# A change to a kernel

A Trainium2 kernel in raw Bass. Each change is traced through the code before it is run; then its result is given, and at the end why.

## The inputs

From the reference program:

~~~python
kernel_name = 'mk_decoder_postln_d1_seqx_r4_8f1ff5'
~~~

The reference program's inputs, by name, type and shape:

~~~text
x: float32 [32, 256, 256]
ctx_1024: float32 [32, 256, 256]
mask_BxS2_bk1: bool [32, 256]
L0_attn_ln1_w: float32 [4, 256]
L0_attn_conv_w: float32 [4, 256, 4]
L0_attn_conv_b: float32 [4, 256]
L0_attn_wi: float32 [4, 4, 64, 64]
L0_attn_wf: float32 [4, 4, 64, 64]
L0_attn_wz: float32 [4, 4, 64, 64]
L0_attn_wo: float32 [4, 4, 64, 64]
L0_attn_rker: float32 [4, 4, 64, 4, 64]
L0_attn_cell_b: float32 [4, 4, 4, 64]
L0_attn_gn_w: float32 [4, 256]
L0_attn_ln2_w: float32 [4, 256]
L0_attn_ff_up: float32 [4, 256, 672]
L0_attn_ff_down: float32 [4, 336, 256]
L0_attn_post_w: float32 [256]
L0_xattn_Wq: float32 [256, 1024]
L0_xattn_Wkv: float32 [256, 2048]
L0_xattn_Wo: float32 [1024, 256]
L0_xattn_bo: float32 [256]
L0_ffn_w_gate: float32 [1024, 256]
L0_ffn_w_up: float32 [1024, 256]
L0_ffn_w_down: float32 [256, 1024]
~~~

## The kernel

This version passes the check below. Parts that the changes do not touch are left out, as marked.

~~~python
from contextlib import ExitStack
import concourse.bass as bass
from concourse import mybir
F32 = mybir.dt.float32
F16 = mybir.dt.float16
BF16 = mybir.dt.bfloat16
U8 = mybir.dt.uint8
U32 = mybir.dt.uint32
ACT = mybir.ActivationFunctionType
ALU = mybir.AluOpType
AX_X = mybir.AxisListType.X
P = 128
B, S, D = 32, 256, 256
LAYERS, DH, TAPS, UP = 4, 64, 4, 336
HEADS = D // DH
HALF = D // P
GATES = 4
# ... lines 18 to 26 left out
XRING, NRING, MRING, ORING = 6, 4, 4, 4
# ... lines 28 to 44 left out
def carried(nc, ctx, a):
    def sb(name, shape, dt=F32):
        return ctx.enter_context(nc.sbuf_tensor(name, shape, dt))
    k = {"gate": sb("gate", [P, QT, FF]), "hidden": sb("hidden_f32", [P, QT, FF]), "scores": sb("scores", [P, SHARED, 2 * S]),
# ... lines 49 to 56 left out
    for n in range(HALF):
        for c in range(0, INNER, 512):
            at = n * INNER + c
            pieces.append((flat(k["gate"][:])[:, at:at + 512], a["wq"][:, n, c:c + 512]))
# ... lines 61 to 80 left out
def slstm(nc, ctx, a, x4, pieces):
# ... lines 82 to 85 left out
    bank = ctx.enter_context(nc.psum_tensor("banks", [P, 8, 512], F32))
    UPG, UPV, FD, CV = 4, 5, 6, 7
    wg = sb("gate_weights", [P, LAYERS, HALF, GATES, DH])
    rk = sb("recurrent_weights", [P, LAYERS, HALF, GATES, DH])
# ... lines 90 to 121 left out
    ls = sb("log_normaliser", [P, D])
    v = sb("log_normaliser_minus_i", [P, D])
    fb = sb("softplus_logs", [P, D])
    sf = sb("softplus_of_minus_f", [P, D])
    dl = sb("minus_decay_logit", [P, D])
# ... lines 127 to 129 left out
    stat2, stat1 = sb("bn_stats_ln2", [P, 6]), sb("bn_stats_ln1", [P, 6])
    moments = sb("moments", [P, 18])
    head_stat, mv2, mv1 = moments[:, 0:12].rearrange("p (n k) -> p n k", k=6), moments[:, 13:15], moments[:, 16:18]
# ... lines 133 to 137 left out
    xm = sb("after_cell", [P, MRING, D])
# ... lines 139 to 142 left out
    xnt = sb("normed_features", [P, NRING, HALF, P])
# ... lines 144 to 150 left out
    xnt_ready, xmt_ready, ht_ready, hidt_ready = (sem("normed_transposed"), sem("after_cell_transposed"), sem("h_transposed"),
                                                  sem("hidden_transposed"))
    rec_done, cen_ready = sem("recurrence_done"), sem("centred_ready")
    g_done, up_done, down_done = sem("gate_rows_done"), sem("up_done"), sem("down_done")
    xnt_copied, xmt_copied, ht_copied, hidt_copied = (sem("normed_copied"), sem("after_cell_copied"), sem("h_copied"),
                                                      sem("hidden_copied"))
    growth_exp, growth_log, f_exp, f_log = sem("growth_exp"), sem("growth_log"), sem("f_exp"), sem("f_log")
    log_rstd_done, rstd_done = sem("log_rstd_done"), sem("rstd_done")
    z_done, td_done, o_done, gelu_done, ct_done = (sem("tanh_z_done"), sem("tanh_d_done"), sem("tanh_o_done"),
                                                  sem("gelu_done"), sem("tanh_conv_done"))
    hid_done, grown, ls_done, v_done, sf_done, d_ready = (sem("hid_done"), sem("growth_done"), sem("normaliser_done"),
                                                         sem("minus_i_done"), sem("softplus_done"), sem("decay_ready"))
    gn_stat, ln2_stat, ln2_mv, ln1_stat, ln1_mv = [sem(n) for n in (
        "gn_stat", "ln2_stat", "ln2_mean_var", "ln1_stat", "ln1_mean_var")]
    yn_done, xm_done, xn_done, cell_added, cell_scaled, ratio_done, h_done, xs_done, xo_done = [sem(n) for n in (
# ... lines 166 to 170 left out
    def gates_of(j):
        q = 2 * (j % 2)
        return bank[:, q:q + 2, :].rearrange("p r (n g d) -> p r n g d", n=HALF, g=GATES)
    def gate(j, g):
        return gates_of(j).rearrange("p r n g d -> p (r n) g d")[:, :, g, :]
# ... lines 176 to 178 left out
    def reach(engine, semaphore, count):
        if count > 0:
            engine.wait_ge(semaphore, count)
# ... lines 182 to 185 left out
    def heads(ap):
        return ap.rearrange("p (h d) -> p h d", h=HEADS)
# ... lines 188 to 191 left out
    with nc.Block() as block:
        @block.sync
        def _(sy):
            for dst, src in ((wg, a["gate_w"]), (rk, a["rker"]), (up, a["ff_up"]), (down, a["ff_down"]), (conv_w, a["conv_w"]), (conv_b, a["conv_b"]),
# ... lines 196 to 198 left out
            sy.dma_start(xr[group(0), 0, :], a["x"][0]).then_inc(first_x, DMA)
            sy.wait_ge(bias_made, 10)
            sy.dma_start(bias[64:64 + 3 * LAYERS, 512:BIAS], bias[0:3 * LAYERS, 512:BIAS]).then_inc(bias_moved, DMA)
            sy.dma_start(pick16[64:64 + 3 * LAYERS, :], pick16[0:3 * LAYERS, :]).then_inc(bias_moved, DMA)
            sy.wait_ge(first_x, DMA)
            def row(rows_, j):
                return rows_[j:j + 1].rearrange("o b d -> b (o d)")
            for j in range(STEPS):
                reach(sy, xm_done, j - 1)
                reach(sy, x_loaded, DMA * j)
                sy.dma_start(xr[group(0), (j + 1) % XRING, :], row(a["x"], j + 1)).then_inc(x_loaded, DMA)
                sy.wait_ge(xo_done, j + 1)
                reach(sy, x_moved, DMA * j)
                reach(sy, x_stored, DMA * j)
                sy.dma_start(xr[32:128, (j + 1) % XRING, :], xo[0:96, j % ORING, :]).then_inc(x_moved, DMA)
                sy.dma_start(row(x4, j), xo[96:128, j % ORING, :]).then_inc(x_stored, DMA)
                if 0 <= j - FIRST_PIECE < len(pieces):
                    dst, src, done = pieces[j - FIRST_PIECE]
                    sy.dma_start(dst, src).then_inc(done, DMA)
            sy.wait_ge(x_loaded, STEPS * DMA)
            sy.wait_ge(x_moved, STEPS * DMA)
            sy.wait_ge(x_stored, STEPS * DMA)
        @block.tensor
        def _(pe):
            def transposes(b, at, src, done):
                for n in range(HALF):
                    mm = nc.tensor.transpose(bank[:, b, at + n * P:at + (n + 1) * P], src[:, n * P:(n + 1) * P], ident[:])
                mm.then_inc(done, 1)
            def by_head(j, w, src, g0, g1):
                for n in range(HALF):
                    for l in range(LAYERS):
                        for odd in range(2):
                            r = slice(DH * odd, DH * odd + DH)
                            at = n * GATES * DH
                            mm = nc.tensor.matmul(bank[group(l), 2 * (j % 2) + odd, at + g0 * DH:at + g1 * DH], src[r, n, group(l)],
                                                  w[r, l, n, g0:g1, :].rearrange("p g d -> p (g d)"), start=False, stop=True,
                                                  skip_group_check=True)
                return mm
            def add_bias(j):
                for l in range(LAYERS):
                    for odd in range(2):
                        r = slice(DH * odd, DH * odd + DH)
                        mm = nc.tensor.matmul(bank[group(l), 2 * (j % 2) + odd, :], pick16[r, group(l)], bias[r, 512 * odd:512 * odd + 512],
                                              start=True, stop=False, skip_group_check=True)
                return mm
            def centred():
                for n in range(HALF):
                    for l in range(LAYERS):
                        for odd in range(2):
                            r = slice(DH * odd, DH * odd + DH)
                            at = UP + n * DH
                            mm = nc.tensor.matmul(bank[group(l), UPG + odd, at:at + DH], ht[r, n, group(l)], gnc[r, l, n, :],
                                                  start=n == 0, stop=True, skip_group_check=True)
                return mm
            def feed_up(b, at):
                for n in range(HALF):
                    for l in range(LAYERS):
                        mm = nc.tensor.matmul(bank[group(l), b, 0:UP], xmt[:, n, group(l)], up[:, l, n, at:at + UP], start=n == 0,
                                              stop=n == HALF - 1, skip_group_check=True)
                return mm
            def feed_down():
                for i in range(UTILES):
                    for l in range(LAYERS):
                        mm = nc.tensor.matmul(bank[group(l), FD, 0:D], hidt[:, i, group(l)], down[:, l, i, :],
                                              start=i == 0, stop=i == UTILES - 1, skip_group_check=True)
                return mm
            def hidden_features(j):
                for i in range(UTILES):
                    mm = nc.tensor.transpose(hidden_of(j)[:, i, :], hid[:, i * UT:(i + 1) * UT], ident[:])
                return mm
            pe.wait_ge(w_step, UP_SCALED)
            for l in range(LAYERS):
                for m in range(2):
                    for n in range(HALF):
                        mm = nc.tensor.matmul(bank[:, 2 * l + m, 0:UP], mean_w[:], up[:, l, n, m * UP:(m + 1) * UP], start=n == 0,
                                              stop=n == HALF - 1)
            mm.then_inc(up_means, 1)
            pe.wait_ge(w_ready, 1)
            pe.wait_ge(const_made, 4)
            pe.wait_ge(bias_moved, 2 * DMA)
# ... lines 279 to 288 stand in the diff
                by_head(j, wg, xst, 0, 2)
# ... lines 290 to 295 stand in the diff
                pe.wait_ge(xmt_copied, j + 1)
# ... lines 297 to 306 stand in the diff
            def copy(dst, src, scale=1.0):
                return nc.scalar.activation(dst, src, ACT.Copy, scale=scale)
            def both(ap):
                return ap.rearrange("p n t -> p (n t)")
            nc.scalar.preload_act_table(ACT.Gelu)
# ... lines 312 to 319 stand in the diff
                nc.scalar.activation(ct[:], part[:, j % 2, 0], ACT.Tanh).then_inc(ct_done, 1)
                reach(act, g_done, j)
                reach(act, rstd_done, j)
                nc.scalar.activation(gl[:], bank[:, UPG, 0:UP], ACT.Gelu, scale=rs2).then_inc(gelu_done, 1)
                nc.scalar.preload_act_table_set(LOG_EXP)
# ... lines 325 to 338 stand in the diff
                nc.scalar.activation(rstd[:], lrs[:], ACT.Exp, scale=-0.5).then_inc(rstd_done, 1)
                act.wait_ge(rec_done, j + 1)
                nc.scalar.activation(heads(fb[:]), gate(j, 1), ACT.Exp).then_inc(f_exp, 1)
                copy(both(xmt[:]), bank[:, CV, D:]).then_inc(xmt_copied, 1)
                act.wait_ge(f_exp, j + 1)
                nc.scalar.activation(fb[:], fb[:], ACT.Ln, bias=1.0).then_inc(f_log, 1)
                nc.scalar.preload_act_table(ACT.Gelu)
            act.wait_ge(f_log, STEPS)
        @block.vector
        def _(dve):
            n = 0
            for buf, val in ((xr, 0.0), (h, 0.0), (half_r, 0.0), (ls, NEVER), (dl, 0.0), (xm, 0.0), (xst, 0.0), (prod, 0.0), (hid, 0.0),
                             (hidt, 0.0), (xnt, 0.0), (xmt, 0.0), (gl, 0.0), (xn, 0.0), (stat2, 0.0), (rstd, 0.0), (eps, EPS), (bias, 0.0), (pick16, 0.0),
                             (mean_w, 1.0 / D), (begun, 0.25 * H_SCALE), (never, 0.0)):
                nc.vector.memset(buf[:], val).then_inc(w_step, 1)
                n += 1
            dve.wait_ge(w_step, n)
            for l in range(LAYERS):
                nc.vector.memset(begun[group(l), 0:LAG * l + LEAD + 1], 0.0).then_inc(w_step, 1)
                nc.vector.memset(never[group(l), 0:LAG * l + LEAD + 1], NEVER).then_inc(w_step, 1)
                n += 2
            nc.vector.bn_stats(stat2[:], xm[:, 0]).then_inc(w_step, 1)
            n += 1
            dve.wait_ge(w_step, n)
            dve.sem_inc(zeroed, 1)
            dve.wait_ge(w_loaded, DMA * LOADS)
            for l in range(LAYERS):
                for m in range(HALF):
                    nc.vector.tensor_scalar(up[:, l, m, :], up[:, l, m, :], ln2[:, l, m:m + 1], None, ALU.mult).then_inc(w_step, 1)
                    n += 1
            assert n == UP_SCALED, n
            dve.wait_ge(const_made, 4)
            for l in range(LAYERS):
                for m in range(HALF):
                    w_ = wg[:, l, m, 2:4, :].rearrange("p g d -> p (g d)")
                    nc.vector.tensor_scalar(w_, w_, ln1[:, l, m:m + 1], None, ALU.mult).then_inc(w_step, 1)
            nc.vector.scalar_tensor_tensor(out=conv_w[:], in0=conv_w[:], scalar=0.5, in1=ln1[:][:, :, :, None].broadcast_to(
                [P, LAYERS, HALF, TAPS]), op0=ALU.mult, op1=ALU.mult).then_inc(w_step, 1)
            for w_ in (wg, rk):
                f_ = w_[:].rearrange("p l h g d -> p (l h) g d")[:, :, 1, :]
                nc.vector.tensor_scalar(f_, f_, -1.0, None, ALU.mult).then_inc(w_step, 1)
            for r in (0, 64):
                nc.vector.tensor_scalar(centre[r:r + DH, :], ident[r:r + DH, r:r + DH], -1.0 / DH, None, ALU.add).then_inc(w_step, 1)
            n += LAYERS * HALF + 5
            dve.wait_ge(w_step, n)
            nc.vector.tensor_tensor(gnc[:].rearrange("p l n d -> p (l n) d"), gnc[:].rearrange("p l n d -> p (l n) d"),
                                    centre[:, None, :].broadcast_to([P, LAYERS * HALF, DH]), ALU.mult).then_inc(w_step, 1)
            n += 1
            for k in range(TAPS):
                w_ = conv_w[:, :, :, TAPS - 1 - k].rearrange("p l n -> p n l")
                nc.vector.tensor_copy(taps[:, k], w_[:, :, :, None].broadcast_to([P, HALF, LAYERS, B])).then_inc(w_step, 1)
            for turn_ in range(2):
                for k in range(TAPS + 1):
                    b_ = conv_b[:].rearrange("p l n -> p n l")
                    nc.vector.tensor_scalar(part[:, turn_, k].rearrange("p (n l b) -> p n l b", n=HALF, l=LAYERS),
                                            b_[:, :, :, None].broadcast_to([P, HALF, LAYERS, B]), 0.5, None, ALU.mult).then_inc(w_step, 1)
            n += TAPS + 2 * (TAPS + 1)
            f_ = rows[:, 0:1024].rearrange("p (h g d) -> p h g d", h=HEADS, g=GATES)[:, :, 1, :]
            nc.vector.tensor_scalar(f_, f_, -1.0, None, ALU.mult).then_inc(bias_made, 1)
            nc.vector.tensor_reduce(part_of[:], which[:].rearrange("p g k -> p k g"), AX_X, ALU.add).then_inc(bias_made, 1)
            dve.wait_ge(bias_made, 2)
            nc.vector.tensor_scalar(rows_hi[:], rows[:], ROW_SCALE, None, ALU.mult).then_inc(bias_made, 1)
            dve.wait_ge(bias_made, 3)
            nc.vector.scalar_tensor_tensor(out=rows_rest[:], in0=rows[:], scalar=ROW_SCALE, in1=rows_hi[:], op0=ALU.mult,
                                           op1=ALU.subtract).then_inc(bias_made, 1)
            dve.wait_ge(bias_made, 4)
            nc.vector.tensor_copy(rows_mid[:], rows_rest[:]).then_inc(bias_made, 1)
            dve.wait_ge(bias_made, 5)
            nc.vector.tensor_tensor(rows_lo[:], rows_rest[:], rows_mid[:], ALU.subtract).then_inc(bias_made, 1)
            nc.vector.tensor_scalar(bias[0:3 * LAYERS], rows_hi[:], part_of[:, 0:1], None, ALU.mult).then_inc(bias_made, 1)
            dve.wait_ge(bias_made, 7)
            nc.vector.scalar_tensor_tensor(out=bias[0:3 * LAYERS], in0=rows_mid[:], scalar=part_of[:, 1:2], in1=bias[0:3 * LAYERS], op0=ALU.mult,
                                           op1=ALU.add).then_inc(bias_made, 1)
            dve.wait_ge(bias_made, 8)
            nc.vector.scalar_tensor_tensor(out=bias[0:3 * LAYERS], in0=rows_lo[:], scalar=part_of[:, 2:3], in1=bias[0:3 * LAYERS], op0=ALU.mult,
                                           op1=ALU.add).then_inc(bias_made, 1)
            nc.vector.tensor_scalar(pick16[0:3 * LAYERS], pick[:], 1.0 / ROW_SCALE, None, ALU.mult).then_inc(bias_made, 1)
            dve.wait_ge(up_means, 1)
            for l in range(LAYERS):
                for m in range(HALF):
                    w_ = up[:, l, m, :].rearrange("p (k n) -> p k n", k=2)
                    nc.vector.tensor_tensor(w_, w_, bank[:, 2 * l:2 * l + 2, 0:UP], ALU.subtract).then_inc(w_step, 1)
                    n += 1
            dve.wait_ge(w_step, n)
            for b in (UPG, UPV):
                nc.vector.memset(bank[:, b, :], 0.0).then_inc(w_step, 1)
                n += 1
            dve.wait_ge(w_step, n)
            dve.wait_ge(bias_made, 10)
            dve.sem_inc(w_ready, 1)
            dve.wait_ge(first_gates, 1)
# ... lines 430 to 450 stand in the diff
                reach(dve, up_done, j)
                dve.wait_ge(gelu_done, j + 1)
                nc.vector.scalar_tensor_tensor(out=hid[:], in0=bank[:, UPV, 0:UP], scalar=rs2, in1=gl[:], op0=ALU.mult,
                                               op1=ALU.mult).then_inc(hid_done, 1)
                dve.wait_ge(ct_done, j + 1)
                nc.vector.scalar_tensor_tensor(out=xst[:].rearrange("p n t -> p (n t)"), in0=ct[:], scalar=1.0, in1=part[:, j % 2, 0],
                                               op0=ALU.add, op1=ALU.mult).then_inc(xs_done, 1)
# ... lines 458 to 468 stand in the diff
                dve.wait_ge(grown, j + 1)
                dve.wait_ge(hidt_copied, j + 1)
                if j < STARTED:
                    nc.vector.scalar_tensor_tensor(out=heads(ls[:]), in0=heads(sp[:]), scalar=never[:, j:j + 1], in1=gate(j - 1, 0),
                                                   op0=ALU.add, op1=ALU.add).then_inc(ls_done, 1)
                else:
                    nc.vector.tensor_tensor(heads(ls[:]), heads(sp[:]), gate(j - 1, 0), ALU.add).then_inc(ls_done, 1)
                dve.wait_ge(rstd_done, j + 1)
                nc.vector.tensor_scalar(by_half(xn[:], "r n d"), by_half(xr[:, j % XRING, :], "r n d", False), mv1[:, 0:1], rs1,
                                        ALU.subtract, ALU.mult).then_inc(xn_done, 1)
                dve.wait_ge(cen_ready, j + 1)
                for r in range(2):
                    for n in range(HALF):
                        at = slice(r * P + n * DH, r * P + n * DH + DH)
                        add = nc.vector.scalar_tensor_tensor(out=xm[:, j % MRING, at], in0=bank[:, UPG + r, UP + n * DH:UP + n * DH + DH],
# ... lines 484 to 503 stand in the diff
            nc.gpsimd.memset(ones[:], 1.0).then_inc(made, 1)
            nc.gpsimd.memset(onesr[:], 1.0).then_inc(made, 1)
            pool.wait_ge(made, 2)
            nc.gpsimd.affine_select(out=ident[:], in_=ones[:], compare_op=ALU.is_equal, fill=0.0, base=0,
                                    pattern=[[1, P]], channel_multiplier=-1).then_inc(const_made, 1)
            nc.gpsimd.affine_select(out=which[:], in_=onesr[:, 0:3 * LAYERS].rearrange("p (g k) -> p g k", k=3), compare_op=ALU.is_equal, fill=0.0,
                                    base=0, pattern=[[3, LAYERS], [1, 3]], channel_multiplier=-1).then_inc(const_made, 1)
            nc.gpsimd.affine_select(out=pick[:].rearrange("p (g b) -> p g b", b=B), in_=onesr[:].rearrange("p (g b) -> p g b", b=B),
                                    compare_op=ALU.is_ge, fill=0.0, base=0, pattern=[[-3, LAYERS], [0, B]],
                                    channel_multiplier=1).then_inc(const_made, 1)
            pool.wait_ge(const_made, 3)
            nc.gpsimd.affine_select(out=pick[:].rearrange("p (g b) -> p g b", b=B), in_=pick[:].rearrange("p (g b) -> p g b", b=B),
                                    compare_op=ALU.is_ge, fill=0.0, base=2, pattern=[[3, LAYERS], [0, B]],
                                    channel_multiplier=-1).then_inc(const_made, 1)
            pool.wait_ge(w_ready, 1)
            def products(i, n, j):
                return nc.gpsimd.tensor_tensor(prod[:, i:i + n], xnt[:, j % NRING].rearrange("p n t -> p (n t)")[:, None, :].broadcast_to(
                    [P, n, HALF * P]), taps[:, i:i + n].rearrange("p k n l b -> p k (n l b)"), ALU.mult)
            for j in range(STEPS):
                new, old = part[:, j % 2], part[:, (j + 1) % 2]
                reach(pool, xnt_copied, j)
                reach(pool, conv_done, j)
                products(0, 1, j - 1).then_inc(taps_first, 1)
                products(1, 1, j - 1).then_inc(taps_second, 1)
                reach(pool, sum2_done, j)
                pool.wait_ge(taps_second, j + 1)
                nc.gpsimd.tensor_tensor(new[:, 0:2], prod[:, 0:2], old[:, 1:3], ALU.add).then_inc(conv_done, 1)
                products(2, 2, j - 1).then_inc(taps_rest, 1)
                pool.wait_ge(taps_rest, j + 1)
                nc.gpsimd.tensor_tensor(new[:, 3], prod[:, 3], new[:, 4], ALU.add).then_inc(sum3_done, 1)
                nc.gpsimd.tensor_tensor(new[:, 2], prod[:, 2], old[:, 3], ALU.add).then_inc(sum2_done, 1)
            pool.wait_ge(sum2_done, STEPS)
            pool.wait_ge(sum3_done, STEPS)
def attend_and_feed(nc, ctx, a, x4, out, kept):
    def sb(name, shape, dt=F32):
        return ctx.enter_context(nc.sbuf_tensor(name, shape, dt))
    def sem(name):
        return ctx.enter_context(nc.semaphore(name))
    SLOTS = 2
    QT = S // P
    RING, QUADS = 8, AHEADS // 4
    SCORES, UBANKS, OUTB, FFB = 3, 5, 5, 6
    AV, DEN = SCORES, SCORES + 1
    QUARTERS, ROUNDS = 4, 4
    SPLIT, UNITS = 2 * QUARTERS, 3 * QUARTERS
    W_SCALE = 16.0
    S_SCALE = SCALE / W_SCALE ** 2
    bank = ctx.enter_context(nc.psum_tensor("banks2", [P, 8, 512], F32))
    w_hi = sb("qkv_weights_hi", [P, 3, HALF, INNER], F16)
    w_lo = sb("qkv_weights_lo", [P, 3, HALF, INNER], F16)
    wo_hi, wo_lo = sb("wo_hi", [P, APAIRS, D], F16), sb("wo_lo", [P, APAIRS, D], F16)
    gate, hf, pr, psum, xt, cb, ff_raw, post, bo, mask_words = [kept[n] for n in (
        "gate", "hidden", "scores", "sums", "x", "context", "ff", "post", "bo", "mask")]
    ff_t = sb("ff_ternary", [P, 3, HALF * FF], BF16)
    ff_part = sb("ff_abs_sums", [P, 3])
    ff_mean = sb("ff_mean_abs", [P, 3])
    ff_half, ff_minus_half = sb("ff_half_mean", [P, 3]), sb("ff_minus_half_mean", [P, 3])
    mask_u8 = mask_words[:].bitcast(U8).rearrange("p (k b) -> p k b", k=KT)
    top = sb("score_top", [P, KT, B])
    onesf = sb("ones_f32", [P, P])
    identf = sb("identity_f32", [P, P])
    onesb = sb("ones_bf16", [P, P], BF16)
    identb = sb("identity_bf16", [P, P], BF16)
    eps = sb("eps2", [P, 1])
    x4t = sb("layers_out", [P, SLOTS, QT, D])
    x1 = sb("x1_tokens", [P, QT, D])
    x1b = sb("x1_plus_bo", [P, SLOTS, QT, D])
    pstat, pmv, plr, prs = (sb("x1_bn_stats", [P, QT, 6]), sb("x1_mean_var", [P, QT, 2]), sb("x1_log_rstd", [P, QT]),
                            sb("x1_rstd", [P, QT]))
    xc_hi = sb("batch_inputs_hi", [P, SLOTS, 2, HALF, S], F16)
    xc_lo = sb("batch_inputs_lo", [P, SLOTS, 2, HALF, S], F16)
    q_hi, q_lo = sb("q_hi", [P, APAIRS, S], F16), sb("q_lo", [P, APAIRS, S], F16)
    k_hi, k_lo = sb("k_hi", [P, APAIRS, S], F16), sb("k_lo", [P, APAIRS, S], F16)
    v = sb("v_tokens", [P, KT, AHEADS, ADH])
    ones32 = sb("ones_for_sums", [P, 32])
    den = sb("denominator_log", [P, 2, S])
    ot = sb("attended", [P, 2, 2, S])
    ot_hi, ot_lo = sb("attended_hi", [P, APAIRS, S], F16), sb("attended_lo", [P, APAIRS, S], F16)
    xa = sb("x_plus_attended", [P, QT, D])
    x2 = sb("x2", [P, QT, D])
    stat = sb("bn_stats", [P, QT, 6])
# ... lines 585 to 609 left out
    unit_ready, hi_done, lo_done, v_done = sem("unit_ready"), sem("unit_hi_done"), sem("unit_lo_done"), sem("v_done")
# ... lines 611 to 618 left out
    down_ready, z_done, zmv_done, zrstd_step, res_done = (sem("down_ready"), sem("z_done"), sem("zmv_done"),
                                                          sem("zrstd_step"), sem("res_done"))
    w_raw = [gate[:].rearrange("p a n -> p (a n)"), hf[:].rearrange("p a n -> p (a n)"),
# ... lines 622 to 641 left out
    with nc.Block() as block:
# ... lines 643 to 671 left out
        def _(pool):
            def context_split(n):
# ... lines 674 to 679 left out
                nc.gpsimd.tensor_tensor(xc_lo[:, i, 1], cb[:, i], xc_hi[:, i, 1], ALU.subtract).then_inc(in_split, 1)
# ... lines 681 to 690 left out
            def attended_lo(j, q):
                pool.wait_ge(ot_hi_done, QUADS * j + q + 1)
                nc.gpsimd.tensor_tensor(ot_lo[:, 2 * q:2 * q + 2, :], ot[:, q % 2], ot_hi[:, 2 * q:2 * q + 2, :],
                                        ALU.subtract).then_inc(ot_split, 1)
# ... lines 695 to 721 left out
        def _(pe):
            def unit(j, u):
# ... lines 724 to 730 left out
                if u >= SPLIT + 2:
                    pe.wait_ge(v_done, QUARTERS * j + u - SPLIT - 1)
                elif u >= UBANKS and (j > 0 or u != SPLIT + 1):
                    pe.wait_ge(lo_done, SPLIT * j + u - UBANKS + 1)
                elif j == 0 and u == UBANKS - 1:
                    pe.wait_ge(v_done, QUARTERS)
# ... lines 737 to 789 left out
            def attend(j, q, half):
                n = QUADS * j + q
                if half == 0:
                    pe.wait_ge(exp_done, 4 * (n + 1))
                    if q == 0:
                        pe.wait_ge(v_done, QUARTERS * (j + 1))
# ... lines 796 to 825 left out
            def feed_in(j, r):
# ... lines 827 to 831 left out
                if r == 0 and j > 0:
                    pe.wait_ge(z_done, QT * j)
# ... lines 834 to 919 left out
        def _(act):
# ... lines 921 to 933 left out
            def silu(j, r):
                tt, c = r // 2, r % 2
                act.wait_ge(gu_ready, ROUNDS * j + r + 1)
                nc.scalar.activation(gate[:, tt, c * 512:(c + 1) * 512], bank[:, FFB, :], ACT.Silu,
# ... lines 938 to 943 left out
            def unit_hi(j, u):
# ... lines 945 to 949 left out
                else:
                    kt, c = divmod(u - SPLIT, 2)
                    nc.scalar.activation(v[:, kt, 8 * c:8 * c + 8, :].rearrange("p i d -> p (i d)"), bank[:, unit_bank(u), :],
                                         ACT.Copy).then_inc(v_done, 1)
# ... lines 954 to 1049 left out
        def _(dve):
# ... lines 1051 to 1058 left out
            def mean_var(j, src, src_done, done, stat_, mv_):
                for tt in range(QT):
                    dve.wait_ge(src_done, QT * j + tt + 1)
                    nc.vector.bn_stats(stat_[:, tt, :], src[:, tt, :]).then_inc(done, 1)
                for tt in range(QT):
                    dve.wait_ge(done, 2 * QT * j + tt + 1)
                    nc.vector.bn_aggr(mv_[:, tt, :], stat_[:, tt, :]).then_inc(done, 1)
            def normalise(j, dst, src, step, done, mv_, rstd_):
                dve.wait_ge(step, 2 * j + 2)
                for tt in range(QT):
                    nc.vector.tensor_scalar(dst[:, tt, :], src[:, tt, :], mv_[:, tt, 0:1], rstd_[:, tt:tt + 1], ALU.subtract,
# ... lines 1070 to 1106 left out
            def h_round_up(j, tt):
                round_up(tt, hf, gate, hquant_step, QUANT_H * j + ROUNDS + 3)
            def h_round_down(j, tt):
                round_down(tt, gate, hq, hquant_step, h_quantised(j, tt))
            def unit_lo(j, u):
                hi, lo = unit_parts(u)
                dve.wait_ge(hi_done, SPLIT * j + u + 1)
                nc.vector.tensor_tensor(lo, bank[:, unit_bank(u), :], hi, ALU.subtract).then_inc(lo_done, 1)
            def gated(j, r):
                tt, c = r // 2, r % 2
                dve.wait_ge(gate_done, ROUNDS * j + r + 1)
                nc.vector.scalar_tensor_tensor(out=hf[:, tt, c * 512:(c + 1) * 512], in0=bank[:, FFB + 1, :], scalar=deq[:, tt, 1:2],
                                               in1=gate[:, tt, c * 512:(c + 1) * 512], op0=ALU.mult, op1=ALU.mult).then_inc(h_done, 1)
# ... lines 1120 to 1127 left out
            def last_attended_lo(j):
# ... lines 1129 to 1131 left out
                nc.vector.tensor_tensor(ot_lo[:, 2 * q:2 * q + 2, :], ot[:, q % 2], ot_hi[:, 2 * q:2 * q + 2, :],
                                        ALU.subtract).then_inc(ot_split, 1)
            def fed(j):
                for tt in range(QT):
                    dve.wait_ge(down_ready, QT * j + tt + 1)
                    nc.vector.scalar_tensor_tensor(out=z[:, tt, :], in0=bank[:, FFB + tt, 0:D], scalar=deq[:, tt, 2:3],
                                                   in1=x2[:, tt, :], op0=ALU.mult, op1=ALU.add).then_inc(z_done, 1)
                mean_var(j, z, z_done, zmv_done, zstat, zmv)
            def x1_moments(n, second):
# ... lines 1141 to 1144 left out
                for tt in range(QT):
                    if second:
                        dve.wait_ge(x1_step, base + tt + 1)
                    nc.vector.bn_stats(pstat[:, tt, :], src[:, tt, :]).then_inc(x1_mom, 1)
                for tt in range(QT):
                    dve.wait_ge(x1_mom, MOMENTS * n + 2 * QT * second + tt + 1)
                    nc.vector.bn_aggr(pmv[:, tt, :], pstat[:, tt, :]).then_inc(x1_mom, 1)
            def x1_centre(n):
                for tt in range(QT):
                    dve.wait_ge(x1_mom, MOMENTS * n + QT + tt + 1)
                    nc.vector.scalar_tensor_tensor(out=x4t[:, n % SLOTS, tt, :], in0=x4t[:, n % SLOTS, tt, :], scalar=pmv[:, tt, 0:1],
                                                   in1=post[:], op0=ALU.subtract, op1=ALU.mult).then_inc(x1_step, 1)
# ... lines 1157 to 1163 left out
            def x1_second_norm(n):
# ... lines 1165 to 1168 left out
                for tt in range(QT):
                    nc.vector.tensor_scalar(x1[:, tt, :], xt[:, n % SLOTS, tt, :], pmv[:, tt, 0:1], prs[:, tt:tt + 1], ALU.subtract,
                                            ALU.mult).then_inc(x1_step, 1)
            def x1_lo(n):
                i = n % SLOTS
                dve.wait_ge(x1_hi_done, n + 1)
                nc.vector.tensor_tensor(xc_lo[:, i, 0].rearrange("p h s -> p (h s)"), bank[:, FFB, :],
                                        xc_hi[:, i, 0].rearrange("p h s -> p (h s)"), ALU.subtract).then_inc(x1_split, 1)
# ... lines 1177 to 1183 left out
            def weight_lo(m):
                nc.vector.scalar_tensor_tensor(out=w_lo[:, m].rearrange("p h n -> p (h n)"), in0=w_raw[m], scalar=W_SCALE,
                                               in1=w_hi[:, m].rearrange("p h n -> p (h n)"), op0=ALU.mult, op1=ALU.subtract).then_inc(w_split, 1)
            def first_lows():
# ... lines 1188 to 1210 left out
                nc.vector.scalar_tensor_tensor(out=wo_lo[:].rearrange("p t n -> p (t n)"), in0=wo_raw, scalar=W_SCALE,
                                               in1=wo_hi[:].rearrange("p t n -> p (t n)"), op0=ALU.mult, op1=ALU.subtract).then_inc(wo_split, 1)
# ... lines 1213 to 1228 left out
            def ternary(m):
                dve.wait_ge(ff_below, m + 1)
                nc.vector.scalar_tensor_tensor(out=ff_t[:, m, :], in0=ff_raw[:, m, :], scalar=ff_half[:, m:m + 1], in1=ff_t[:, m, :],
                                               op0=ALU.is_gt, op1=ALU.subtract).then_inc(ff_op, 1)
# ... lines 1233 to 1328 left out
def kernel(**inputs):
# ... lines 1330 to 1344 left out
    gates = gates.reshape(LAYERS, GATES, 2, HALF, DH, DH).transpose(2, 5, 0, 3, 1, 4).reshape(P, LAYERS, HALF, GATES, DH)
    rker = g["L0_attn_rker"].reshape(LAYERS, 2, HALF, DH, GATES, DH).transpose(1, 3, 0, 2, 4, 5).reshape(P, LAYERS, HALF, GATES, DH)
# ... lines 1347 to 1368 left out
~~~

## The check

Each version is built for the chip and then run in the instruction-level simulator with its race detector on. The run must end, and the outputs must be finite and agree with the reference within bounds. A version can fail by a data race, a semaphore race, a deadlock, NaN or inf, wrong values, a read of memory that it has not written, or a refusal by the build. The simulator fills memory that was never written with NaN and refuses most reads of bytes that still belong to an earlier tile.

## Change 1, to the kernel above

~~~diff
--- before.py
+++ after.py
@@ -279,10 +279,10 @@
             add_bias(0)
             add_bias(1).then_inc(first_gates, 1)
             for j in range(STEPS):
+                transposes(CV, D, xm[:, (j - 1) % MRING], xmt_ready)
                 transposes(CV, 0, xn, xnt_ready)
                 pe.wait_ge(h_done, HALF * (j + 1))
                 transposes(FD, D, h, ht_ready)
-                transposes(CV, D, xm[:, (j - 1) % MRING], xmt_ready)
                 pe.wait_ge(hid_done, j + 1)
                 hidden_features(j - 1).then_inc(hidt_ready, 1)
                 pe.wait_ge(xs_done, j + 1)
@@ -290,6 +290,10 @@
                 pe.wait_ge(ht_copied, j + 1)
                 by_head(j, rk, ht, 0, GATES).then_inc(rec_done, 1)
                 centred().then_inc(cen_ready, 1)
+                pe.wait_ge(ls_done, j + 1)
+                add_bias(j + 1)
+                pe.wait_ge(xnt_copied, j + 1)
+                by_head(j + 1, wg, xnt[:, j % NRING], 2, GATES)
                 pe.wait_ge(hidt_copied, j + 1)
                 pe.wait_ge(grown, j + 1)
                 feed_down().then_inc(down_done, 1)
@@ -297,10 +301,6 @@
                 pe.wait_ge(xm_done, j + 1)
                 feed_up(UPG, 0).then_inc(g_done, 1)
                 feed_up(UPV, UP).then_inc(up_done, 1)
-                pe.wait_ge(ls_done, j + 1)
-                add_bias(j + 1)
-                pe.wait_ge(xnt_copied, j + 1)
-                by_head(j + 1, wg, xnt[:, j % NRING], 2, GATES)
             pe.wait_ge(up_done, STEPS)
         @block.scalar
         def _(act):
@@ -312,8 +312,8 @@
             act.wait_ge(first_gates, 1)
             for j in range(STEPS):
                 reach(act, v_done, j)
+                nc.scalar.activation(gate(j - 1, 2), gate(j - 1, 2), ACT.Tanh).then_inc(z_done, 1)
                 nc.scalar.activation(gate(j - 1, 3), gate(j - 1, 3), ACT.Tanh, scale=0.5).then_inc(o_done, 1)
-                nc.scalar.activation(gate(j - 1, 2), gate(j - 1, 2), ACT.Tanh).then_inc(z_done, 1)
                 reach(act, d_ready, j)
                 nc.scalar.activation(td[:], dl[:], ACT.Tanh, scale=-0.5).then_inc(td_done, 1)
                 act.wait_ge(conv_done, j + 1)
@@ -325,14 +325,12 @@
                 nc.scalar.activation(spb[:], dl[:], ACT.Exp).then_inc(growth_exp, 1)
                 act.wait_ge(ht_ready, j + 1)
                 copy(both(ht[:]), bank[:, FD, D:], 1.0 / H_SCALE).then_inc(ht_copied, 1)
-                act.wait_ge(xmt_ready, j + 1)
                 copy(both(xnt[:, j % NRING]), bank[:, CV, 0:D]).then_inc(xnt_copied, 1)
                 act.wait_ge(growth_exp, j + 1)
                 act.wait_ge(ht_copied, j + 1)
                 nc.scalar.activation(bank[:, FD, D:], spb[:], ACT.Ln, bias=1.0).then_inc(growth_log, 1)
                 act.wait_ge(hidt_ready, j + 1)
                 copy(hidt[:], hidden_of(j - 1)).then_inc(hidt_copied, 1)
-                act.wait_ge(gn_stat, HALF * (j + 1))
                 act.wait_ge(ln1_mv, j + 1)
                 nc.scalar.activation(lrs[:], variances, ACT.Ln, bias=eps[:]).then_inc(log_rstd_done, 1)
                 act.wait_ge(log_rstd_done, j + 1)
@@ -430,21 +428,22 @@
             dve.wait_ge(first_x, DMA)
             for j in range(STEPS):
                 cell = gate(j - 1, 2)
-                dve.wait_ge(z_done, j + 1)
+                dve.wait_ge(o_done, j + 1)
                 nc.vector.scalar_tensor_tensor(out=cell, in0=heads(half_r[:]), scalar=-2.0 / H_SCALE, in1=cell, op0=ALU.mult,
                                                op1=ALU.add).then_inc(cell_added, 1)
                 dve.wait_ge(cell_added, j + 1)
                 dve.wait_ge(td_done, j + 1)
                 nc.vector.scalar_tensor_tensor(out=cell, in0=heads(td[:]), scalar=1.0, in1=cell, op0=ALU.add,
                                                op1=ALU.mult).then_inc(cell_scaled, 1)
-                reach(dve, ln2_stat, j)
-                nc.vector.bn_aggr(mv2, stat2[:]).then_inc(ln2_mv, 1)
                 dve.wait_ge(cell_scaled, j + 1)
                 nc.vector.scalar_tensor_tensor(out=heads(half_r[:]), in0=cell,
                                                scalar=0.25 * H_SCALE if j >= STARTED else begun[:, j:j + 1],
                                                in1=heads(half_r[:]), op0=ALU.mult, op1=ALU.add).then_inc(ratio_done, 1)
                 dve.wait_ge(ratio_done, j + 1)
                 for n in range(HALF):
+                    if n == 1:
+                        reach(dve, ln2_stat, j)
+                        nc.vector.bn_aggr(mv2, stat2[:]).then_inc(ln2_mv, 1)
                     nc.vector.scalar_tensor_tensor(out=h[:, n * P:(n + 1) * P].rearrange("p (r d) -> p r d", r=2),
                                                    in0=gates_of(j - 1)[:, :, n, 3, :], scalar=1.0, in1=heads_of(half_r[:], n),
                                                    op0=ALU.add, op1=ALU.mult).then_inc(h_done, 1)
@@ -458,11 +457,11 @@
                 reach(dve, x_moved, DMA * j)
                 reach(dve, x_loaded, DMA * j)
                 nc.vector.bn_stats(stat1[:], xr[:, j % XRING, :]).then_inc(ln1_stat, 1)
-                dve.wait_ge(ln1_stat, j + 1)
-                nc.vector.bn_aggr(mv1, stat1[:]).then_inc(ln1_mv, 1)
                 for n in range(HALF):
                     dve.wait_ge(h_done, HALF * j + n + 1)
                     nc.vector.bn_stats(head_stat[:, n, :], h[:, n * P:(n + 1) * P].rearrange("p (r d) -> p d r", r=2)).then_inc(gn_stat, 1)
+                dve.wait_ge(ln1_stat, j + 1)
+                nc.vector.bn_aggr(mv1, stat1[:]).then_inc(ln1_mv, 1)
                 dve.wait_ge(growth_log, j + 1)
                 nc.vector.scalar_tensor_tensor(out=sp[:], in0=bank[:, FD, D:], scalar=40.0, in1=dl[:], op0=ALU.min,
                                                op1=ALU.max).then_inc(grown, 1)
@@ -484,20 +483,21 @@
                                                              scalar=rs[:, 2 * n + r:2 * n + r + 1], in1=xr[:, (j - 3) % XRING, at],
                                                              op0=ALU.mult, op1=ALU.add)
                 add.then_inc(xm_done, 1)
+                dve.wait_ge(ls_done, j + 1)
+                nc.vector.tensor_tensor(heads(v[:]), heads(ls[:]), gate(j, 0), ALU.subtract).then_inc(v_done, 1)
+                dve.wait_ge(xm_done, j + 1)
+                nc.vector.bn_stats(stat2[:], xm[:, j % MRING]).then_inc(ln2_stat, 1)
                 dve.wait_ge(f_log, j + 1)
                 nc.vector.scalar_tensor_tensor(out=heads(sf[:]), in0=heads(fb[:]), scalar=40.0, in1=gate(j, 1), op0=ALU.min,
                                                op1=ALU.max).then_inc(sf_done, 1)
-                dve.wait_ge(ls_done, j + 1)
-                nc.vector.tensor_tensor(heads(v[:]), heads(ls[:]), gate(j, 0), ALU.subtract).then_inc(v_done, 1)
+                dve.wait_ge(sf_done, j + 1)
+                dve.wait_ge(v_done, j + 1)
+                nc.vector.scalar_tensor_tensor(out=dl[:], in0=v[:], scalar=-60.0, in1=sf[:], op0=ALU.max,
+                                               op1=ALU.subtract).then_inc(d_ready, 1)
                 dve.wait_ge(down_done, j + 1)
                 reach(dve, x_moved, DMA * (j - ORING + 1))
                 reach(dve, x_stored, DMA * (j - ORING + 1))
                 nc.vector.tensor_tensor(xo[:, j % ORING], bank[:, FD, 0:D], xm[:, (j - 2) % MRING], ALU.add).then_inc(xo_done, 1)
-                dve.wait_ge(v_done, j + 1)
-                nc.vector.scalar_tensor_tensor(out=dl[:], in0=v[:], scalar=-60.0, in1=sf[:], op0=ALU.max,
-                                               op1=ALU.subtract).then_inc(d_ready, 1)
-                dve.wait_ge(xm_done, j + 1)
-                nc.vector.bn_stats(stat2[:], xm[:, j % MRING]).then_inc(ln2_stat, 1)
             dve.wait_ge(xo_done, STEPS)
         @block.gpsimd
         def _(pool):
~~~

### Trace

1. Hunks in order.
 - PE top: `transposes(CV, D, xm...)` moves ahead of `transposes(CV, 0, xn...)` (bank 7).
 - PE: `add_bias(j + 1)` and `by_head(j + 1, wg, xnt...)`, with their `ls_done` and `xnt_copied` waits, move ahead of `feed_down` (banks 0-3).
 - ACT: tanh of gate 2 now precedes gate 3.
 - ACT: waits on `xmt_ready` and `gn_stat` go.
 - DVE: waits on `o_done` instead of `z_done`; `bn_aggr(mv2)` slides between the two h halves; `bn_aggr(mv1)` follows the head stats.
 - DVE tail: order becomes v, `bn_stats(stat2)`, sf, dl, xo; formerly sf, v, xo, dl, stat2.

2. Bank 7. Is xm ready at the loop top? Trip j reads xm[(j-1)%4]; trip j-1 ended behind `pe.wait_ge(xm_done, j)`. Trip 0 reads slot 3, which the memset of `xm` zeroed. Columns D: were last read by the xmt copy, and `pe.wait_ge(xmt_copied, j)` preceded feed_up in trip j-1; the xnt copy is covered by `xnt_copied`. Both orderings hold.

3. ACT's xnt copy without `xmt_ready`: could PE still be writing bank 7? ACT first waits `ht_ready` at j+1, and the h transposes follow both CV transposes. The Trainium skill's TensorE page says matmuls start and complete in program order, so bank 7 is quiet.

4. Moved `add_bias(j + 1)`: banks 2*((j+1)%2)+odd, the parity of gates j-1. At j=5 these are banks 0 and 1, holding gates 4. Readers in trip 5 are the tanhs, cell, h, and finally `ls` through `gate(j - 1, 0)`. The wait `ls_done` 6 covers them. `hidden_of` is not printed, but ls waits `hidt_copied` 6, so its copy is finished too. Parity-j readers use banks 2 and 3.
 Does the earlier wait close a cycle? ls needs `grown` and `hidt_copied`, which need h, hid and hidden_features, all earlier on PE; `xnt_copied` needs `ht_ready`, also earlier. ls does not need `down_done`. No cycle.

5. Statistics. `ln1_mv` now comes after both `gn_stat` increments on the strict-FIFO DVE, so the wait at j+1 follows them. mv2 precedes all of these. Overwrite in the next trip is held by `rstd_done`. Nothing is lost with the removed wait.

6. Tanh swap. Cell waits `o_done` j+1, the second of the two tanhs, so both finish before DVE touches those banks; h reads gate 3 later. Sound.

7. ACT entry: `reach(act, v_done, j)`. What does that exclude? Gates j-1 occupy the same two banks in all four gate columns. In trip j-1 DVE reads `gate(j-1, 0)` for v and `gate(j-1, 1)` for sf. Formerly sf preceded v, so `v_done` = j meant both reads were finished. Now v is before sf.
 Take j=5 on ACT: trip 4 ends with Ln giving `f_log` 5, then the Gelu table preload. Trip 5 needs `v_done` 5, obtainable before sf has begun. ACT then reads and writes `gate(4, 2)` in banks 0 and 1. DVE's sf waits `f_log` 5 and reads `gate(4, 1)` in banks 0 and 1. Does another semaphore order them? `d_ready` would, but ACT waits for it after both tanhs. `sf_done` is waited only on DVE. So nothing orders sf with tanh z or tanh o.
 The bytes differ, 64-column strips, yet all 128 partitions are shared. The Trainium skill's PSUM page says two engines in the same bank and quadrant collide even at disjoint columns. The table preload gives sf a head start, which is timing and not an ordering.

8. A second pair: v at trip j reads `gate(j, 0)` after `ls_done` and `cen_ready`; ACT's `f_exp` reads `gate(j, 1)` after `rec_done` and `rstd_done`. Formerly v sat behind `f_log`, hence behind f_exp. Now `f_log` is waited after v, so f_exp and v are unordered in the same banks. The page counts read against read as a collision too.

9. Remaining tail. dl is written after v and sf; ACT's reads of the old dl are behind `growth_log`. Putting xo after dl adds no cycle, since `down_done` needs only ls, hidt, xnt and grown. stat2 follows xm with a wait at j+1. PE's h transpose into bank 6 is held by h of the next trip, after xo. These are sound.

10. Weighing: values and progress look intact. The missing order between sf and the next tanh in one PSUM bank exists on every trip, with v against f_exp beside it. A detector that judges by ordering would stop here in an early step; one that judges by actual overlap could miss both. A data race on a PSUM bank is the forecast.

Verdict before the run: it fails with a data race (chance of passing: 30 in 100).

### Result

The version failed with a data race.

~~~text
PsumBankConflict: PSUM bank conflict (core 0): DVE READ(banks) and the earlier Activation READ(banks) both use PSUM bank 0, partitions 0-31, and nothing orders them: the earlier instruction is Activation instruction #13 and engine DVE is only synchronized with Activation instructions through #12.
Prior Instruction I-35598 : ACT Activation wait:S[recurrence_done]>=1 out=[dt.float32@softplus_logs_set:[[256, 128], [1, 256]]] in=[dt.float32@banks_set+64:[[4096, 128], [256, 4], [1, 64]], 0, 1, 0] func=ActivationFunctionType.Exp  update:S[f_exp]++1
Current Instruction I-44087 : DVE TensorTensor wait:S[normaliser_done]>=1 out=[dt.float32@log_normaliser_minus_i_set:[[256, 128], [1, 256]]] in=[dt.float32@log_normaliser_set:[[256, 128], [1, 256]], dt.float32@banks_set:[[4096, 128], [256, 4], [1, 64]]] op=AluOpType.subtract  update:S[minus_i_done]++1
~~~

## Trying a fix

Step 8 found it: the message's I-44087 is v in trip 0, reading `gate(0, 0)`; I-35598 is `f_exp`, ACT #13, beyond DVE's #12, in bank 0. The v read needs `f_exp`; step 7's sibling needs `sf_done` before the tanhs. Both waits keep the new order.

~~~diff
--- before.py
+++ after.py
@@ -312,5 +312,5 @@
             act.wait_ge(first_gates, 1)
             for j in range(STEPS):
-                reach(act, v_done, j)
+                reach(act, sf_done, j)
                 nc.scalar.activation(gate(j - 1, 2), gate(j - 1, 2), ACT.Tanh).then_inc(z_done, 1)
                 nc.scalar.activation(gate(j - 1, 3), gate(j - 1, 3), ACT.Tanh, scale=0.5).then_inc(o_done, 1)
@@ -485,4 +485,5 @@
                 add.then_inc(xm_done, 1)
                 dve.wait_ge(ls_done, j + 1)
+                dve.wait_ge(f_exp, j + 1)
                 nc.vector.tensor_tensor(heads(v[:]), heads(ls[:]), gate(j, 0), ALU.subtract).then_inc(v_done, 1)
                 dve.wait_ge(xm_done, j + 1)
~~~

`f_exp` at j + 1 puts v behind the ACT read, and `sf_done` at j puts both tanhs behind sf and the earlier v. No cycle appears: `f_exp` needs nothing from v, and sf in the previous trip needs only `f_log`, which ACT has already issued. Both counts rise once a trip. The remaining risk is a fault behind this first one, in the moved PE work or in left-out lines such as `hidden_of`; passing is likely. Chance of passing: 86 in 100.

The patched version passed the check.

The check passed, so the reported pair is ordered. The `sf_done` line was not run alone, and the patched version was not run on a chip. The patch cures the fault. It gives up the overlap of v, and of the DVE work behind it, with the Exp, and the overlap of the tanhs with sf and with the `bn_stats` ahead of sf. The forecast's sf "needs only `f_log`" is false: DVE is first held by `dve.wait_ge(ls_done, j + 1)` and `dve.wait_ge(xm_done, j + 1)`.

## Why change 1 failed

Before the change, v stood behind `dve.wait_ge(f_log, j + 1)`, and the Ln that raises `f_log` itself waits for `f_exp`, so the Exp was finished.

The deciding rule, any two engines on one bank and 32-partition quadrant, reads included, is in the Trainium skill's PSUM page. That page reports an error and mostly wrong data for colliding reads, so a run on a chip would go wrong when the two overlap; this version was not run there.

The trace in hindsight. The forecast was right. Step 8 decided it: it names exactly the reported pair and the lost `f_log` wait. Step 7's pair, sf against the next tanhs, was not the one reported; the patched version orders it with `reach(act, sf_done, j)`, so the results neither confirm nor refute it separately. Step 10 ranked step 7's pair first, while the message met step 8's on the first trip; its "exists on every trip" does not fit sf against the next tanh, since the last trip has no next tanh. Its doubt about the detector is settled: "nothing orders them" is the test reported. Step 4 met the unprinted `hidden_of` with the `hidt_copied` wait in front of ls, which holds whichever bank it names.

To carry over. When a PSUM access moves ahead of a semaphore wait, list every access to that bank and 32-partition quadrant by another engine that the wait had ordered, reads of other columns included, and find what orders each one now.
